# Attention softmax: one shift path for both layers, separate semaphores for maximum and shifted scores, and removal of unused names

A Trainium2 kernel in raw Bass, reviewed for correctness before it was run.

## The reference

~~~python
import numpy as np
import jax
import jax.numpy as jnp
def _softmax(x, axis=-1):
    return jax.nn.softmax(x, axis=axis)
def _gelu(x):
    return jax.nn.gelu(x, approximate=True)
def _silu(x):
    return jax.nn.silu(x)
def _sigmoid(x):
    return jax.nn.sigmoid(x)
def _layernorm(x, axis=-1, eps=1e-05):
    m = jnp.mean(x, axis=axis, keepdims=True)
    v = jnp.var(x, axis=axis, keepdims=True)
    return (x - m) / jnp.sqrt(v + eps)
def _scatter_add(tgt, idx, src, axis=0):
    return tgt.at[idx].add(src)
def _segment_sum(src, seg, n):
    return jax.ops.segment_sum(src, seg, n)
kernel_name = 'mk_flamingo_gated_d2_seqx_r4_f7f0a2'
def setup_inputs(seed: int=0):
    np.random.seed(seed)
    _w = jnp.asarray
    def _rec_inputs():
        import jax
        import jax.numpy as jnp
        _rk = jax.random.key(seed)
        x = 7.22e-05 + 1 * jax.random.normal(jax.random.fold_in(_rk, 1), (8, 256, 256), jnp.float32)
        _lenS = 256 - jax.random.randint(jax.random.fold_in(_rk, 7), (8,), 0, max(1, 256 // 4) + 1, jnp.int32)
        _lenS2 = 120 - jax.random.randint(jax.random.fold_in(_rk, 8), (8,), 0, max(1, 120 // 4) + 1, jnp.int32)
        _ctx_1024P = jax.random.normal(jax.random.fold_in(_rk, 11), (8, 16, 256), jnp.float32)
        _ctx_1024c = jax.random.dirichlet(jax.random.fold_in(_rk, 511), 0.3 * jnp.ones((16,), jnp.float32), (8, 120))
        _ctx_1024t = jnp.einsum('bsk,bkd->bsd', _ctx_1024c, _ctx_1024P)
        _ctx_1024t = _ctx_1024t * jax.lax.rsqrt(jnp.mean(jnp.square(_ctx_1024t)) + 1e-12) * 0.953939
        ctx_1024 = 4.13588e-05 + 0.999923 * (_ctx_1024t + 0.3 * jax.random.normal(jax.random.fold_in(_rk, 611), (8, 120, 256), jnp.float32))
        _validS = jnp.arange(256)[None, :] < _lenS[:, None]
        _validS2 = jnp.arange(120)[None, :] < _lenS2[:, None]
        _causal = jnp.tril(jnp.ones((256, 256), dtype=bool))
        mask_Bx1x1xS2_ff0 = jnp.where(jnp.ones((8, 1, 1, 120), dtype=bool), 0.0, -1000000000.0).astype(jnp.float32)
        _g = jax.random.normal(jax.random.fold_in(_rk, 9001), (2, 2), jnp.float32)
        _g = jnp.sign(_g) * jnp.maximum(jnp.abs(_g), 1.0) + (_g == 0) * 1.0
        g_xattn = _g[0]
        g_ffn = _g[1]
        return (x, ctx_1024, mask_Bx1x1xS2_ff0, g_xattn, g_ffn)
    x, ctx_1024, mask_Bx1x1xS2_ff0, g_xattn, g_ffn = _rec_inputs()
    def _L0_xattn_setup():
        import jax, jax.numpy as jnp
        import numpy as np
        D_MODEL = 256
        NUM_HEADS = 16
        DEPTH = D_MODEL // NUM_HEADS
        def _split_heads(x):
            B, S, _ = x.shape
            return x.reshape(B, S, NUM_HEADS, DEPTH).transpose(0, 2, 1, 3)
        key = jax.random.key(seed)
        ks = jax.random.split(key, 12)
        B, S = (4, 512)
        scale = 1.0 / np.sqrt(D_MODEL)
        inp = {'query': jax.random.normal(ks[0], (B, S, D_MODEL), dtype=jnp.float32), 'key': jax.random.normal(ks[1], (B, S, D_MODEL), dtype=jnp.float32), 'value': jax.random.normal(ks[2], (B, S, D_MODEL), dtype=jnp.float32), 'mask': jnp.zeros((B, 1, 1, S), dtype=jnp.float32), 'Wq': jax.random.normal(ks[3], (D_MODEL, D_MODEL), dtype=jnp.float32) * scale, 'bq': jnp.zeros((D_MODEL,), dtype=jnp.float32), 'Wk': jax.random.normal(ks[4], (D_MODEL, D_MODEL), dtype=jnp.float32) * scale, 'bk': jnp.zeros((D_MODEL,), dtype=jnp.float32), 'Wv': jax.random.normal(ks[5], (D_MODEL, D_MODEL), dtype=jnp.float32) * scale, 'bv': jnp.zeros((D_MODEL,), dtype=jnp.float32), 'Wo': jax.random.normal(ks[6], (D_MODEL, D_MODEL), dtype=jnp.float32) * scale, 'bo': jnp.zeros((D_MODEL,), dtype=jnp.float32)}
        return inp
    _L0_xattn_all = _L0_xattn_setup()
    _L0_xattn_in = {k: v for k, v in _L0_xattn_all.items() if k in ('Wq', 'bq', 'Wk', 'bk', 'Wv', 'bv', 'Wo', 'bo')}
    del _L0_xattn_all
    def _L0_ffn_setup():
        import jax, jax.numpy as jnp
        import numpy as np
        B, S, D = (4, 512, 256)
        E, K, I = (8, 2, 688)
        key = jax.random.key(seed)
        k0, k1, k2, k3, k4 = jax.random.split(key, 5)
        return {'x': jax.random.normal(k0, (B, S, D), jnp.float32), 'router_w': jax.random.normal(k1, (D, E), jnp.float32) * 0.02, 'w_gate': jax.random.normal(k2, (E, D, I), jnp.float32) * 0.02, 'w_up': jax.random.normal(k3, (E, D, I), jnp.float32) * 0.02, 'w_down': jax.random.normal(k4, (E, I, D), jnp.float32) * 0.02}
    _L0_ffn_all = _L0_ffn_setup()
    _L0_ffn_in = {k: v for k, v in _L0_ffn_all.items() if k in ('router_w', 'w_gate', 'w_up', 'w_down')}
    del _L0_ffn_all
    def _L1_xattn_setup():
        import jax, jax.numpy as jnp
        import numpy as np
        EMBED_DIM = 256
        NUM_HEADS = 16
        HEAD_DIM = EMBED_DIM // NUM_HEADS
        B, NQ, K = (2, 512, 512)
        key = jax.random.key(seed)
        ks = jax.random.split(key, 11)
        s = 1.0 / np.sqrt(EMBED_DIM)
        return {'Q_input': jax.random.normal(ks[0], (B, NQ, EMBED_DIM), jnp.float32), 'K_input': jax.random.normal(ks[1], (B, K, EMBED_DIM), jnp.float32), 'V_input': jax.random.normal(ks[2], (B, K, EMBED_DIM), jnp.float32), 'Wq': jax.random.normal(ks[3], (EMBED_DIM, EMBED_DIM), jnp.float32) * s, 'bq': jnp.zeros((EMBED_DIM,), jnp.float32), 'Wk': jax.random.normal(ks[4], (EMBED_DIM, EMBED_DIM), jnp.float32) * s, 'bk': jnp.zeros((EMBED_DIM,), jnp.float32), 'Wv': jax.random.normal(ks[5], (EMBED_DIM, EMBED_DIM), jnp.float32) * s, 'bv': jnp.zeros((EMBED_DIM,), jnp.float32), 'Wo': jax.random.normal(ks[6], (EMBED_DIM, EMBED_DIM), jnp.float32) * s, 'bo': jnp.zeros((EMBED_DIM,), jnp.float32)}
    _L1_xattn_all = _L1_xattn_setup()
    _L1_xattn_in = {k: v for k, v in _L1_xattn_all.items() if k in ('Wq', 'bq', 'Wk', 'bk', 'Wv', 'bv', 'Wo', 'bo')}
    del _L1_xattn_all
    def _L1_ffn_setup():
        import jax, jax.numpy as jnp
        import numpy as np
        B, T, C = (4, 512, 256)
        NUM_EXPERTS = 8
        TOP_K = 2
        D_EXPERT = 4 * C * TOP_K // NUM_EXPERTS
        key = jax.random.key(seed)
        k0, k1, k2, k3 = jax.random.split(key, 4)
        x = jax.random.normal(k0, (B, T, C), dtype=jnp.float32)
        router_w = jax.random.normal(k1, (NUM_EXPERTS, C), dtype=jnp.float32) * 0.02
        w1_all = jax.random.normal(k2, (NUM_EXPERTS, C, D_EXPERT), dtype=jnp.float32) * 0.02
        w2_all = jax.random.normal(k3, (NUM_EXPERTS, D_EXPERT, C), dtype=jnp.float32) * 0.02
        return {'x': x, 'router_w': router_w, 'w1_all': w1_all, 'w2_all': w2_all}
    _L1_ffn_all = _L1_ffn_setup()
    _L1_ffn_in = {k: v for k, v in _L1_ffn_all.items() if k in ('router_w', 'w1_all', 'w2_all')}
    del _L1_ffn_all
    return {'x': x, 'ctx_1024': ctx_1024, 'mask_Bx1x1xS2_ff0': mask_Bx1x1xS2_ff0, 'g_xattn': g_xattn, 'g_ffn': g_ffn, 'L0_xattn_Wq': _L0_xattn_in['Wq'], 'L0_xattn_bq': _L0_xattn_in['bq'], 'L0_xattn_Wk': _L0_xattn_in['Wk'], 'L0_xattn_bk': _L0_xattn_in['bk'], 'L0_xattn_Wv': _L0_xattn_in['Wv'], 'L0_xattn_bv': _L0_xattn_in['bv'], 'L0_xattn_Wo': _L0_xattn_in['Wo'], 'L0_xattn_bo': _L0_xattn_in['bo'], 'L0_ffn_router_w': _L0_ffn_in['router_w'], 'L0_ffn_w_gate': _L0_ffn_in['w_gate'], 'L0_ffn_w_up': _L0_ffn_in['w_up'], 'L0_ffn_w_down': _L0_ffn_in['w_down'], 'L1_xattn_Wq': _L1_xattn_in['Wq'], 'L1_xattn_bq': _L1_xattn_in['bq'], 'L1_xattn_Wk': _L1_xattn_in['Wk'], 'L1_xattn_bk': _L1_xattn_in['bk'], 'L1_xattn_Wv': _L1_xattn_in['Wv'], 'L1_xattn_bv': _L1_xattn_in['bv'], 'L1_xattn_Wo': _L1_xattn_in['Wo'], 'L1_xattn_bo': _L1_xattn_in['bo'], 'L1_ffn_router_w': _L1_ffn_in['router_w'], 'L1_ffn_w1_all': _L1_ffn_in['w1_all'], 'L1_ffn_w2_all': _L1_ffn_in['w2_all']}
def reference(x, ctx_1024, mask_Bx1x1xS2_ff0, g_xattn, g_ffn, L0_xattn_Wq, L0_xattn_bq, L0_xattn_Wk, L0_xattn_bk, L0_xattn_Wv, L0_xattn_bv, L0_xattn_Wo, L0_xattn_bo, L0_ffn_router_w, L0_ffn_w_gate, L0_ffn_w_up, L0_ffn_w_down, L1_xattn_Wq, L1_xattn_bq, L1_xattn_Wk, L1_xattn_bk, L1_xattn_Wv, L1_xattn_bv, L1_xattn_Wo, L1_xattn_bo, L1_ffn_router_w, L1_ffn_w1_all, L1_ffn_w2_all):
    import jax
    import jax.numpy as jnp
    def _L0_xattn_ref(query, key, value, mask, Wq, bq, Wk, bk, Wv, bv, Wo, bo):
        import jax, jax.numpy as jnp
        import numpy as np
        D_MODEL = 256
        NUM_HEADS = 16
        DEPTH = D_MODEL // NUM_HEADS
        def _split_heads(x):
            B, S, _ = x.shape
            return x.reshape(B, S, NUM_HEADS, DEPTH).transpose(0, 2, 1, 3)
        B, Sq, _ = query.shape
        q = _split_heads(query @ Wq + bq)
        k = _split_heads(key @ Wk + bk)
        v = _split_heads(value @ Wv + bv)
        logits = jnp.einsum('bhqd,bhkd->bhqk', q, k) / jnp.sqrt(jnp.float32(DEPTH))
        logits = logits + mask * -1000000000.0
        attn = jax.nn.softmax(logits, axis=-1)
        ctx = jnp.einsum('bhqk,bhkd->bhqd', attn, v)
        ctx = ctx.transpose(0, 2, 1, 3).reshape(B, Sq, D_MODEL)
        return ctx @ Wo + bo
    def _L0_ffn_ref(x, router_w, w_gate, w_up, w_down):
        import jax, jax.numpy as jnp
        import numpy as np
        B, S, D = (4, 512, 256)
        E, K, I = (8, 2, 688)
        orig_shape = x.shape
        d = orig_shape[-1]
        xf = x.reshape(-1, d)
        T = xf.shape[0]
        n_experts = router_w.shape[1]
        probs = jax.nn.softmax(xf @ router_w, axis=-1)
        w, idx = jax.lax.top_k(probs, K)
        w = w / (jnp.sum(w, axis=-1, keepdims=True) + 1e-06)
        combine = jnp.zeros((T, n_experts), xf.dtype).at[jnp.arange(T)[:, None], idx].add(w)
        out = jnp.zeros_like(xf)
        for e in range(n_experts):
            h = jax.nn.silu(xf @ w_gate[e]) * (xf @ w_up[e])
            out = out + combine[:, e:e + 1] * (h @ w_down[e])
        return out.reshape(orig_shape)
    def _L1_xattn_ref(Q_input, K_input, V_input, Wq, bq, Wk, bk, Wv, bv, Wo, bo):
        import jax, jax.numpy as jnp
        import numpy as np
        EMBED_DIM = 256
        NUM_HEADS = 16
        HEAD_DIM = EMBED_DIM // NUM_HEADS
        B, NQ, K = (2, 512, 512)
        b, n_q, _ = Q_input.shape
        k = K_input.shape[1]
        Q = Q_input @ Wq.T + bq
        Kp = K_input @ Wk.T + bk
        V = V_input @ Wv.T + bv
        Q = Q.reshape(b, n_q, NUM_HEADS, HEAD_DIM).transpose(0, 2, 1, 3)
        Kp = Kp.reshape(b, k, NUM_HEADS, HEAD_DIM).transpose(0, 2, 1, 3)
        V = V.reshape(b, k, NUM_HEADS, HEAD_DIM).transpose(0, 2, 1, 3)
        scores = jnp.einsum('bhqd,bhkd->bhqk', Q, Kp) / jnp.sqrt(jnp.float32(HEAD_DIM))
        weights = jax.nn.softmax(scores, axis=-1)
        attn = jnp.einsum('bhqk,bhkd->bhqd', weights, V)
        attn = attn.transpose(0, 2, 1, 3).reshape(b, n_q, EMBED_DIM)
        return attn @ Wo.T + bo
    def _L1_ffn_ref(x, router_w, w1_all, w2_all):
        import jax, jax.numpy as jnp
        import numpy as np
        B, T, C = (4, 512, 256)
        NUM_EXPERTS = 8
        TOP_K = 2
        D_EXPERT = 4 * C * TOP_K // NUM_EXPERTS
        b, t, c = x.shape
        x_flat = x.reshape(-1, c)
        router_logits = x_flat @ router_w.T
        top_k_logits, top_k_idx = jax.lax.top_k(router_logits, TOP_K)
        router_probs = jax.nn.softmax(top_k_logits, axis=-1)
        hidden = jnp.einsum('nc,ecd->ned', x_flat, w1_all)
        hidden = jnp.square(jax.nn.relu(hidden))
        out_all = jnp.einsum('ned,edc->nec', hidden, w2_all)
        sel = jnp.take_along_axis(out_all, top_k_idx[:, :, None], axis=1)
        out = jnp.sum(sel * router_probs[:, :, None], axis=1)
        return out.reshape(b, t, c)
    x = x + jnp.tanh(g_xattn[0]) * _L0_xattn_ref(_layernorm(x, axis=-1), ctx_1024, ctx_1024, mask_Bx1x1xS2_ff0, L0_xattn_Wq, L0_xattn_bq, L0_xattn_Wk, L0_xattn_bk, L0_xattn_Wv, L0_xattn_bv, L0_xattn_Wo, L0_xattn_bo)
    x = x + jnp.tanh(g_ffn[0]) * _L0_ffn_ref(_layernorm(x, axis=-1), L0_ffn_router_w, L0_ffn_w_gate, L0_ffn_w_up, L0_ffn_w_down)
    x = x + jnp.tanh(g_xattn[1]) * _L1_xattn_ref(_layernorm(x, axis=-1), ctx_1024, ctx_1024, L1_xattn_Wq, L1_xattn_bq, L1_xattn_Wk, L1_xattn_bk, L1_xattn_Wv, L1_xattn_bv, L1_xattn_Wo, L1_xattn_bo)
    x = x + jnp.tanh(g_ffn[1]) * _L1_ffn_ref(_layernorm(x, axis=-1), L1_ffn_router_w, L1_ffn_w1_all, L1_ffn_w2_all)
    return x
_drawn_inputs = setup_inputs
def setup_inputs(seed=0):
    import zlib
    import numpy as np
    out = dict(_drawn_inputs(seed))
    spreads = {'g_ffn': (-1.0, 0.6),
     'L0_xattn_bq': (0.0, 0.1),
     'L0_xattn_bk': (0.0, 0.1),
     'L0_xattn_bv': (0.0, 0.1),
     'L0_xattn_bo': (0.0, 0.1),
     'L1_xattn_bq': (0.0, 0.503),
     'L1_xattn_bk': (0.0, 0.8),
     'L1_xattn_bv': (0.0, 0.1),
     'L1_xattn_bo': (0.0, 0.1)}
    factors = {'L0_ffn_router_w': 6.125,
     'L0_ffn_w_gate': 5.259,
     'L0_ffn_w_up': 5.198,
     'L0_ffn_w_down': 5.203,
     'L1_ffn_router_w': 3.837,
     'L1_ffn_w1_all': 3.745,
     'L1_ffn_w2_all': 3.395}
    for name, (base, spread) in spreads.items():
        noise = np.random.default_rng([zlib.crc32(name.encode()), seed]).standard_normal(out[name].shape)
        drawn = base * np.exp(spread * noise) if base else spread * noise
        out[name] = jnp.asarray(drawn.astype(out[name].dtype))
    for name, factor in factors.items():
        out[name] = (out[name] * factor).astype(out[name].dtype)
    return out
~~~

## The kernel before

This version passed the check below.

Parts that the change does not touch are left out, as marked.

~~~python
from contextlib import ExitStack
import concourse.bass as bass
from concourse import mybir
F32 = mybir.dt.float32
BF16 = mybir.dt.bfloat16
I32 = mybir.dt.int32
U32 = mybir.dt.uint32
ALU = mybir.AluOpType
ACT = mybir.ActivationFunctionType
X = mybir.AxisListType.X
P = 128
NEG = -1000000000.0
def need(eng, sem, value):
    if not isinstance(value, int) or value > 0:
        eng.wait_ge(sem, value)
def apart(eng, passed, *waits):
    for sem, v in waits:
        need(eng, sem, v)
    if any(not isinstance(v, int) for _, v in waits):
        eng.sem_inc(passed, 1)
def flamingo_kernel(nc, x, ctx_rows, mask, g_xattn, g_ffn, attn_w, attn_b, router_w, experts, out):
    NB, S, D = x.shape
    K = ctx_rows.shape[1]
    H = 16
    DH = D // H
    HP = P // DH
    KT = D // P
    NT = NB * S // P
    QT = S // P
    NE = router_w[0].shape[1]
    TOPK = 2
    CH = 4 * K
    HID = [experts[0][0].shape[2], experts[1][0].shape[2]]
    KD = [-(-h // P) for h in HID]
    MAX_BLOCKS = (NT * P * TOPK + NE * (P - 1)) // P
    REGION = NT * P + P
    UPW = [2 * HID[0], HID[1]]
    EW = [KT * UPW[l] + KD[l] * D for l in range(2)]
    U3 = 3
    assert MAX_BLOCKS % U3 == 0 and QT == 2 and KT == 2
    xs_dram = nc.dram_tensor("xs_dram", [NE * REGION, D], F32, kind="Internal").ap()
    ys_dram = nc.dram_tensor("ys_dram", [MAX_BLOCKS * P, D], F32, kind="Internal").ap()
    es = ExitStack()
    with es:
        def sb(name, shape, dt=F32):
            return es.enter_context(nc.sbuf_tensor(name, shape, dt))
        def sem(name):
            return es.enter_context(nc.semaphore(name))
# ... lines 49 to 59 left out
        mask3 = sb("mask3", [P, NB, K], BF16)
        ctx_sb = sb("ctx_sb", [P, D])
        ctxT = sb("ctxT", [P, KT, K])
        kT = sb("kT", [P, KT, K])
# ... lines 64 to 69 left out
        rT = sb("rT", [P, KT, P])
        rsum = sb("rsum", [P, QT, H])
        rinv = sb("rinv", [P, QT, H])
        rinv16 = sb("rinv16", [P, H, DH])
# ... lines 74 to 76 left out
        share = sb("share", [P, 3968])
        s_sb = share[:, 0:2 * HP * K].rearrange("p (h n) -> p h n", h=2)
        kbd = share[:, 2 * HP * K:4 * HP * K].rearrange("p (m h k) -> p m h k", m=2, h=HP)
        xg = share[:, 0:768].rearrange("p (u d) -> p u d", u=U3)
        xgT = share[:, 768:1024].rearrange("p (k n) -> p k n", k=KT)
# ... lines 82 to 85 left out
        zrow = y_sb[:, 1, :]
        p_buf = w_all[:, (NE - 1) * EW[0]:(NE - 1) * EW[0] + 2 * H * K].rearrange("p (q n) -> p q n", q=2)
        yg = w_all[:, NE * EW[1]:NE * EW[1] + NB * QT * TOPK * D].rearrange("p (b t k d) -> p b t k d", b=NB, t=QT, k=TOPK)
        mask_bc = share[:, 0:NB * K].rearrange("p (b k) -> p b k", b=NB)
        mask_hi = share[:, NB * K:NB * K + NB * K // 2].bitcast(BF16).rearrange("p (b k) -> p b k", b=NB)
        spare = (NE - 1) * EW[0] + 2 * H * K
        xn2T = w_all[:, spare:spare + D].rearrange("p (k n) -> p k n", k=KT)
        assert 2 * H * K + D <= EW[0]
        mx = sb("mx", [P, 2, HP])
        neg_mx = sb("neg_mx", [P, HP])
        st1 = sb("st1", [P, QT, 6])
        mv1 = sb("mv1", [P, QT, 2])
        ve1 = sb("ve1", [P, QT])
        rstd1 = sb("rstd1", [P, QT])
        st2 = sb("st2", [P, QT, 6])
        mv2 = sb("mv2", [P, QT, 2])
        ve2 = sb("ve2", [P, QT])
        rstd2 = sb("rstd2", [P, QT])
        jc, be, sbx = (share[:, 2048 + n * MAX_BLOCKS:2048 + (n + 1) * MAX_BLOCKS] for n in range(3))
# ... lines 105 to 130 left out
        ident = sb("ident", [P, P])
        hmask = sb("hmask", [P, HP])
        tri = sb("tri", [P, P], BF16)
        ones = sb("ones", [P, P], BF16)
# ... lines 135 to 140 left out
        ps = es.enter_context(nc.psum_tensor("ps", [P, 8, 512], F32))
# ... lines 142 to 147 left out
        L_small1 = sem("layer1_small_loaded")
        L_ctx = sem("ctx_loaded")
        L_exp = sem("experts_loaded")
        L_xg = [sem(f"block_loaded{u}") for u in range(U3)]
# ... lines 152 to 158 left out
        C_v = sem("consts_vector")
        C_a = sem("gates_ready")
        C_q = sem("query_bias_ready")
        C_bo = sem("output_bias_ready")
        p_k, p_xnT, p_q, p_v, p_ctx = (sem(n) for n in ("k_psum", "xn1T_psum", "q_psum", "v_psum", "ctxT_psum"))
        p_s, p_t, p_pv, p_o = (sem(n) for n in ("scores_psum", "probsT_psum", "ctx_chunk_psum", "o_psum"))
        p_x2, p_lg, p_rk = (sem(n) for n in ("xn2T_psum", "logits_psum", "rank_psum"))
        a_k, a_xnT, a_q, a_ctx = (sem(n) for n in ("k_sb_ready", "xn1T_ready", "q_ready", "ctxT_ready"))
        a_t, a_exp, a_rt, a_x2, a_lg = (sem(n) for n in ("probsT_ready", "exp_ready", "rinvT_ready", "xn2T_ready", "logits_ready"))
        a_v, d_sub, d_c = (sem(n) for n in ("v_ready", "max_and_shift_step", "cT_ready"))
        d_o, d_st2, d_mv2, d_xn2 = (sem(n) for n in ("residual_ready", "stats2_ready", "meanvar2_ready", "xn2_ready"))
        d_st1, d_mv1, d_xn1 = (sem(n) for n in ("stats1_ready", "meanvar1_ready", "xn1_ready"))
        d_r1, d_mask, d_rk, d_slot, d_cum = (sem(n) for n in ("route_step", "mask_ready", "rank_read", "slots_ready", "cum_ready"))
        d_r2 = sem("route2_step")
        a_keep = sem("batch_kept")
        d_f = sem("final_route_step")
        d_sum, d_ri, a_re, p_rt = (sem(n) for n in ("sums_ready", "rinv_ready", "rinv_spread", "rinvT_psum"))
        d_m = sem("mask_split_step")
        d_tm = sem("top_max_ready")
        d_comb, d_c1, d_yn = (sem(n) for n in ("combined", "combine_step", "gather_index_ready"))
        g_kbd, g_ve2, g_rs2, g_ve1, g_rs1, g_vp = (sem(n) for n in (
            "kbd_ready", "vareps2", "rstd2_ready", "vareps1", "rstd1_ready", "vpad_ready"))
        f_cnt = sem("count_psum")
        f_exp = sem("top_exp_ready")
        b_x, b_up, b_h, b_hT, b_y = (sem(n) for n in ("blkT_psum", "up_psum", "h_used", "hT_psum", "y_psum"))
        e_x, e_act, e_hT, e_hTv, e_y, e_h = (sem(n) for n in ("blkT_ready", "act_ready", "hT_ready_a", "hT_ready_v", "y_ready", "h_ready"))
        g_z = sem("zeros_ready")
        g_bias = sem("bias_added")
        d_yi = sem("last_indices_ready")
        g_passed, d_passed = sem("pool_passed"), sem("vector_passed")
        block = es.enter_context(nc.Block())
        def run_steps(eng, l, step):
            step(-1, False, True, True, False)
            step(0, True, True, True, False)
            step(1, True, True, True, True)
            with eng.Fori(2, NB - 2) as b:
                step(b, True, True, True, True)
            step(NB - 2, True, True, False, True)
            step(NB - 1, True, False, False, True)
            step(NB, False, False, False, True)
        def run_blocks(eng, l, step):
            for j in range(U3 + 1):
                step(j, j % U3, (j - 1) // U3, j == 0, False)
            with eng.Fori(1, (MAX_BLOCKS - U3) // U3) as i:
                for u in range(U3):
                    step(U3 * i + (1 + u), (1 + u) % U3, i, False, False)
            for j in (MAX_BLOCKS - 2, MAX_BLOCKS - 1):
                step(j, j % U3, (j - 1) // U3, False, j == MAX_BLOCKS - 1)
        def direct(l, qt, h):
            return l == 1 and (qt, h) == (0, 1)
        UP = [[(0, 0, 344), (1, HID[0], 344), (2, 344, 344), (3, HID[0] + 344, 344)], [(0, 0, HID[1])]]
        DOWN = [[(c, min(P, HID[l] - c * P)) for c in range(KD[l])] for l in range(2)]
        def load_expert(eng, l, e):
            slot = w_all[:, bass.ds(e * EW[l], EW[l])]
            ups, down = experts[l][:-1], experts[l][-1]
            dst = slot[:, 0:KT * UPW[l]].rearrange("p (k n) -> p k n", k=KT)
            for i, w in enumerate(ups):
                eng.dma_start(dst[:, :, i * HID[l]:(i + 1) * HID[l]],
                              w[bass.ds(e, 1), :, :].rearrange("e (k p) n -> p (e k) n", p=P)).then_inc(L_exp, 16)
            full = HID[l] // P
            dst = slot[:, KT * UPW[l]:EW[l]].rearrange("p (c n) -> p c n", c=KD[l])
            eng.dma_start(dst[:, 0:full, :],
                          down[bass.ds(e, 1), 0:full * P, :].rearrange("e (c p) n -> p (e c) n", p=P)).then_inc(L_exp, 16)
            if HID[l] % P:
                eng.dma_start(dst[0:HID[l] % P, full, :],
                              down[bass.ds(e, 1), full * P:HID[l], :].rearrange("e p n -> p (e n)")).then_inc(L_exp, 16)
        @block.sync
        def _(sp):
            xv = x.rearrange("b (t p) d -> p (b t) d", p=P)
            def load_ctx(l, b):
                sp.dma_start(ctx_sb[0:K, :], ctx_rows[b % NB if isinstance(b, int) else b, :, :]).then_inc(L_ctx, 16)
            def load_att(l):
                for i in (1, 0, 2, 3):
                    sp.dma_start(w_att[:, i, :, :], attn_w[l][i].rearrange("(k p) n -> p k n", p=P)).then_inc(L_w, 16)
            sp.dma_start(x_sb[:, 0:2, :], xv[:, 0:2, :]).then_inc(L_x[0], 16)
            sp.dma_start(ctx_sb[0:K, :], ctx_rows[0, :, :]).then_inc(L_ctx, 16)
            load_att(0)
            q_b, k_b, v_b, o_b = attn_b[0]
            sp.dma_start(bo[:, 0, :], o_b.unsqueeze(0).to_broadcast([P, D])).then_inc(L_gates, 16)
            sp.dma_start(bv[:, 0, :], v_b.unsqueeze(0).to_broadcast([P, D])).then_inc(L_vr, 16)
# ... lines 239 to 247 left out
            for l in range(2):
                if l == 1:
                    sp.wait_ge(b_y, MAX_BLOCKS)
                    for e in range(NE):
                        load_expert(sp, 1, e)
                with sp.Fori(1, NB) as b:
                    sp.wait_ge(p_ctx, NB * l + b)
                    sp.dma_start(ctx_sb[0:K, :], ctx_rows[bass.ds(b, 1), :, :].rearrange("b k d -> (b k) d")).then_inc(L_ctx, 16)
                    if l == 0:
                        load_expert(sp, 0, b - 1)
                sp.wait_ge(p_ctx, NB * (l + 1))
                if l == 0:
                    sp.dma_start(ctx_sb[0:K, :], ctx_rows[0, :, :]).then_inc(L_ctx, 16)
                    sp.wait_ge(p_o, NT)
                    load_att(1)
# ... lines 263 to 270 left out
                def load_block(j, u):
                    J = MAX_BLOCKS * l + j
                    if not (isinstance(j, int) and j < U3):
                        sp.wait_ge(b_x, J - U3 + 1)
                    row = sp.value_load(xrow_i[0:1, bass.ds(j, 1)], min_val=0, max_val=NE * REGION - P)
                    sp.dma_start(xg[:, u, :], xs_dram[bass.ds(row, P), :]).then_inc(L_xg[u], 16)
# ... lines 277 to 294 left out
        def _(g):
# ... lines 296 to 304 left out
            g.affine_select(out=hmask[:], in_=hmask[:], compare_op=ALU.is_ge, fill=0.0, base=0,
                            pattern=[[-DH, HP]], channel_multiplier=1).then_inc(C_g, 1)
            g.wait_ge(C_g, 8)
            g.affine_select(out=hmask[:], in_=hmask[:], compare_op=ALU.is_ge, fill=0.0, base=DH - 1,
                            pattern=[[DH, HP]], channel_multiplier=-1).then_inc(C_g, 1)
            g.affine_select(out=tri[:], in_=tri[:], compare_op=ALU.is_ge, fill=0.0, base=-1,
                            pattern=[[1, P]], channel_multiplier=-1).then_inc(C_g, 1)
# ... lines 312 to 325 left out
            for l in range(2):
# ... lines 327 to 361 left out
                def step(b, cur, nxt, nn, prev):
                    B = NB * l + b
# ... lines 364 to 369 left out
                    if nxt:
                        g.wait_ge(a_v, B + 2)
                        g.wait_ge(*((L_vr, 32) if l == 0 else (L_small1, 80)))
                        if cur:
                            g.wait_ge(p_pv, 8 * B + 8)
# ... lines 375 to 379 left out
                    if nn:
                        ln1_rstd(B + 2)
                    if prev and not cur:
                        g.wait_ge(p_s, 4 * NB * (l + 1))
                        g.memset(zrow, 0.0).then_inc(g_z, 1)
                    if prev:
                        apart(g, g_passed, (a_keep, (NB - 1) * l + b if cur else 0), (d_slot, B))
                        rows = kept if cur else xn2
                        for t in range(2):
                            for k in range(TOPK):
# ... lines 390 to 406 left out
        def _(a):
# ... lines 408 to 413 left out
            for l in range(2):
                def ctx_evac(B):
                    a.wait_ge(p_ctx, B + 1)
                    if not (isinstance(B, int) and B == 0):
                        a.wait_ge(p_v, B)
                    a.copy(ctxT[:, :, :], ps[:, 7, 0:KT * K].rearrange("p (k n) -> p k n", k=KT)).then_inc(a_ctx, 1)
                def t_evac(U, c):
                    a.wait_ge(p_t, 4 * U + c + 1)
                    need(a, p_pv, 4 * U + c - 1)
                    a.copy(pT[0:K, c % 2, :], ps[0:K, 4 + c % 2, :]).then_inc(a_t, 1)
                def exp(U, qt, h):
                    a.wait_ge(d_sub, 4 * U + 2 * h + 2)
                    need(a, p_t, 4 * U - 4)
                    if direct(l, qt, h):
                        for n in range(HP):
                            c, col = 2 * h + n // 4, (n % 4) * K
                            i = a.activation(p_buf[:, qt, (h * HP + n) * K:(h * HP + n + 1) * K], ps[:, c, col:col + K], ACT.Exp,
                                             bias=neg_mx[:, n:n + 1], accum_out=rsum[:, qt, h * HP + n:h * HP + n + 1])
                        i.then_inc(a_exp, 1)
                        return
                    a.activation(p_buf[:, qt, h * HP * K:(h + 1) * HP * K], s_sb[:, h, :], ACT.Exp).then_inc(a_exp, 1)
                def x2_evac(U):
                    a.wait_ge(p_x2, U + 1)
                    need(a, p_lg, U)
                    a.copy(xn2T[:, :, :], ps[:, 7, 0:KT * P].rearrange("p (k n) -> p k n", k=KT)).then_inc(a_x2, 1)
                def lg_evac(U, B, qt):
                    a.wait_ge(p_lg, U + 1)
                    need(a, d_mask, B)
                    a.copy(logits[:, qt, :], ps[:, 7, 0:NE]).then_inc(a_lg, 1)
# ... lines 443 to 450 left out
                def v_evac(B):
                    a.wait_ge(p_v, B + 1)
                    need(a, g_vp, B)
                    a.copy(v_tmp[0:K, :], ps[0:K, 7, 0:D]).then_inc(a_v, 1)
                def rt_evac(U):
                    a.wait_ge(p_rt, U + 1)
                    need(a, d_c, U)
                    a.copy(rT[:, :, :], ps[:, 6, KT * P:2 * KT * P].rearrange("p (k q) -> p k q", k=KT)).then_inc(a_rt, 1)
                a.wait_ge(*((L_qk, 32) if l == 0 else (L_small1, 80)))
                a.mul(bq4[:, l, :], bq[:, l, :], 0.25).then_inc(C_q, 1)
                ctx_evac(NB * l)
# ... lines 462 to 464 left out
                def step(b, cur, nxt, nn, prev):
                    B = NB * l + b
                    U = 2 * B
# ... lines 468 to 471 left out
                    if nxt:
                        a.wait_ge(p_k, B + 2)
                        need(a, g_kbd, B + 1)
                        for m in range(KT):
                            i = a.activation(kT[:, m, :], ps[:, 7, m * K:(m + 1) * K], ACT.Identity, bias=bk[:, l, m:m + 1])
                        i.then_inc(a_k, 1)
                    if nxt and not cur:
                        v_evac(B + 1)
                        ctx_evac(B + 2)
# ... lines 481 to 535 left out
                a.wait_ge(d_f, 17 + 22 * l)
                a.activation(top8[:, :, :], top8[:, :, :], ACT.Exp).then_inc(f_exp, 1)
                def blk(j, u, i, first, last):
                    J = MAX_BLOCKS * l + j
                    nq = len(UP[l]) // 2 or 1
                    if l == 0:
                        for q in range(2):
                            a.wait_ge(b_up, 4 * j + 2 * q + 1)
                            need(a, e_h, 2 * j - 1 + q)
                            a.activation(act_sb[:, 344 * q:344 * q + 344], ps[:, 2 * q, 0:344], ACT.Silu).then_inc(e_act, 1)
                    else:
                        a.wait_ge(b_up, 4 * MAX_BLOCKS + j + 1)
                        a.wait_ge(e_h, 2 * MAX_BLOCKS + j)
                        a.activation(act_sb[:, 0:HID[1]], ps[:, 0, 0:HID[1]], ACT.Relu).then_inc(e_act, 1)
                    a.wait_ge(b_hT, 2 * j + 1 if l == 0 else 2 * MAX_BLOCKS + j + 1)
                    need(a, b_y, J)
                    n = min(4, KD[l])
                    a.copy(hT[:, 0:n, :], ps[:, 4, 0:n * P].rearrange("p (c n) -> p c n", c=n)).then_inc(e_hT, 1)
                run_blocks(a, l, blk)
        @block.vector
        def _(v):
# ... lines 557 to 566 left out
            for l in range(2):
                F = 22 * l
                def ln1_stats(B, b, loaded=None):
                    if loaded is not None:
                        v.wait_ge(loaded, 16)
                    for t in range(2):
                        v.bn_stats(st1[:, t, :], x_sb[:, 2 * b + t, :] if isinstance(b, int) else
                                   x_sb[:, bass.ds(2 * b + t, 1), :]).then_inc(d_st1, 1)
                    for t in range(2):
# ... lines 576 to 585 left out
                def combine(B, b, gathered, value, gb=0):
                    v.wait_ge(gathered, value)
                    for k in range(TOPK):
                        for t in range(2):
                            if k:
                                v.wait_ge(d_c1, 2 * B + t + 1)
                            xt = x_sb[:, bass.ds(2 * b + t, 1), :]
                            v.scalar_tensor_tensor(
                                out=xt, in0=yg[:, gb, t, k:k + 1, :], scalar=wcomb[:, bass.ds(2 * b + t, 1), k:k + 1].rearrange("p a b -> p (a b)"),
                                in1=xt, op0=ALU.mult, op1=ALU.add).then_inc(d_comb if k else d_c1, 1)
                def next_index(B, b):
                    apart(v, d_passed, (D_ga, 64 * B))
                    v.tensor_copy(ynow[:, :, :], yslot[:, bass.ds(2 * b, 2), :]).then_inc(d_yn, 1)
                def shift(U, qt, h):
                    v.wait_ge(p_s, 2 * U + h + 1)
                    sps = ps[:, 2 * h:2 * h + 2, 0:CH].rearrange("p c (h k) -> p c h k", h=4)
                    s4 = s_sb[:, h, :].rearrange("p (c h k) -> p c h k", c=2, h=4)
                    m4 = mx[:, h, :].rearrange("p (c h) -> p c h", c=2)
                    need(v, a_exp, 2 * U + h - 1)
                    if direct(l, qt, h):
                        v.tensor_reduce(neg_mx[:, :].rearrange("p (c h) -> p c h", c=2), sps, X, ALU.max,
                                        negate=True).then_inc(d_sub, 2)
                        return
                    v.tensor_reduce(m4, sps, X, ALU.max).then_inc(d_sub, 1)
                    v.wait_ge(d_sub, 4 * U + 2 * h + 1)
                    v.tensor_tensor(s4, sps, m4.unsqueeze(3).to_broadcast([P, 2, 4, K]),
                                    ALU.subtract).then_inc(d_sub, 1)
                def totals(U, qt):
                    v.wait_ge(a_exp, 2 * U + 2)
                    n = HP if direct(l, qt, 1) else H
                    v.tensor_reduce(rsum[:, qt, 0:n], p_buf[:, qt, 0:n * K].rearrange("p (h k) -> p h k", h=n), X,
                                    ALU.add).then_inc(d_sum, 1)
                    v.wait_ge(d_sum, U + 1)
                    need(v, a_re, U - 1)
                    v.reciprocal(rinv[:, qt, :], rsum[:, qt, :]).then_inc(d_ri, 1)
                def divide(U):
                    v.wait_ge(p_pv, 4 * U + 4)
                    v.wait_ge(a_rt, U + 1)
                    need(v, p_o, U)
                    v.tensor_tensor(cT[:, :, :], ps[:, 6, 0:KT * P].rearrange("p (k q) -> p k q", k=KT), rT[:, :, :],
                                    ALU.mult).then_inc(d_c, 1)
                def residual(U, T, B, qt):
                    v.wait_ge(p_o, U + 1)
# ... lines 629 to 644 left out
                def route1(B, b):
                    apart(v, d_passed, (a_lg, 2 * B + 2))
                    for t in range(2):
                        v.max(topnow[:, t, :], logits[:, t, :]).then_inc(d_r1, 1)
                    for t in range(2):
                        apart(v, d_passed, (d_r1, 7 * B + t + 1))
# ... lines 651 to 676 left out
                if l == 1:
                    next_index(0, 0)
                    combine(0, 0, D_ga, 64)
                    v.wait_ge(d_comb, 2)
                ln1_stats(NB * l, 0, L_x[0] if l == 0 else None)
                if l == 0:
                    v.wait_ge(L_mask, 16)
# ... lines 684 to 692 left out
                def step(b, cur, nxt, nn, prev):
                    B = NB * l + b
                    U = 2 * B
                    if nn and l == 1:
                        next_index(b + 2, b + 2)
                    if cur:
                        divide(U)
                        totals(U + 1, 1)
                    if nxt:
                        shift(U + 2, 0, 0)
                    if prev:
                        route1(B - 1, b - 1)
                    if cur:
                        residual(U, 2 * b, B, 0)
                    if nxt:
                        shift(U + 2, 0, 1)
                    if cur:
                        ln2_apply(U, 2 * b, B, 0)
                    if prev:
                        route2(B - 1, b - 1)
                    if cur:
                        divide(U + 1)
                    if nn:
                        if l == 1:
                            combine(b + 2, b + 2, D_ga, 64 * (b + 3))
                            apart(v, d_passed, (d_comb, 2 * (b + 2) + 2))
                        if l == 0 and not cur:
                            v.wait_ge(L_x[1], 16)
                        if l == 0 and cur and not prev:
                            v.wait_ge(L_x[2], 16)
                            v.wait_ge(L_x[3], 16)
                        ln1_stats(B + 2, b + 2)
                    if nxt:
                        shift(U + 3, 1, 0)
                    if nn:
                        ln1_apply(B + 2, b + 2)
                    if cur:
                        residual(U + 1, 2 * b + 1, B, 1)
                    if nxt:
                        totals(U + 2, 0)
                        shift(U + 3, 1, 1)
                    if cur:
                        ln2_apply(U + 1, 2 * b + 1, B, 1)
                run_steps(v, l, step)
                bc = lambda t, n: t.unsqueeze(1).to_broadcast([P, n, NE])
                v.wait_ge(d_r1, 7 * NB * (l + 1))
                v.tensor_copy(zsum[:, :], top8[:, :, 0]).then_inc(d_tm, 1)
                v.wait_ge(f_cnt, l + 1)
                v.tensor_copy(cnt[:, :], ps[:, 7, 0:NE]).then_inc(d_f, 1)
                v.wait_ge(d_f, F + 1)
# ... lines 743 to 765 left out
                v.wait_ge(d_f, F + 11)
                v.tensor_reduce(sbx[:, :], cj, X, ALU.max).then_inc(d_f, 1)
                v.wait_ge(d_f, F + 12)
                v.tensor_tensor(jc[:, :], jc[:, :], sbx[:, :], ALU.subtract).then_inc(d_f, 1)
# ... lines 770 to 792 left out
                def blk(j, u, i, first, last):
                    J = MAX_BLOCKS * l + j
                    if first:
                        x_evac(J, j)
                    if l == 0:
                        for q in range(2):
                            v.wait_ge(e_act, 2 * j + q + 1)
                            v.wait_ge(b_up, 4 * j + 2 * q + 2)
                            need(v, b_hT, 2 * j)
                            v.tensor_tensor(h_sb[:, 344 * q:344 * q + 344], act_sb[:, 344 * q:344 * q + 344],
                                            ps[:, 2 * q + 1, 0:344], ALU.mult).then_inc(e_h, 1)
                    else:
                        v.wait_ge(e_act, 2 * MAX_BLOCKS + j + 1)
                        v.wait_ge(b_hT, 2 * MAX_BLOCKS + j)
                        v.tensor_tensor(h_sb[:, 0:HID[1]], act_sb[:, 0:HID[1]], act_sb[:, 0:HID[1]], ALU.mult).then_inc(e_h, 1)
                    if not last:
# ... lines 809 to 811 left out
                    if l == 0:
                        v.wait_ge(b_hT, 2 * j + 2)
                        need(v, b_y, j)
                        v.tensor_copy(hT[:, 4, :], ps[:, 5, 0:P])
# ... lines 816 to 819 left out
                def x_evac(J, j):
                    v.wait_ge(b_x, J + 1)
                    need(v, b_up, 4 * j if l == 0 else 4 * MAX_BLOCKS + j)
                    v.tensor_copy(xgT[:, :, :], ps[:, 7, 0:KT * P].rearrange("p (k n) -> p k n", k=KT)).then_inc(e_x, 1)
                def y_evac(J, u, i):
                    v.wait_ge(b_y, J + 1)
                    need(v, D_y[u], 16 * i + 16 * (MAX_BLOCKS // U3) * l)
                    v.tensor_copy(y_sb[:, u, :], ps[:, 6, 0:D]).then_inc(e_y, 1)
# ... lines 828 to 831 left out
                v.wait_ge(C_v, 3 + 6 * l + 2)
                v.scalar_tensor_tensor(out=zsum[:, :], in0=zsum[:, :], scalar=1e-6 if l == 0 else 0.0, in1=wcomb[:, :, 0],
                                       op0=ALU.mult, op1=ALU.add).then_inc(C_v, 1)
                v.wait_ge(C_v, 3 + 6 * l + 3)
# ... lines 836 to 845 left out
        def _(t):
            t.wait_ge(C_g, 14)
            for l in range(2):
                def ctx_t(B):
                    t.wait_ge(L_ctx, 16 * (B + 1))
                    for k in range(KT):
                        i = t.transpose(ps[:, 7, k * K:(k + 1) * K], ctx_sb[0:K, k * P:(k + 1) * P], ident[0:K, 0:K])
                    i.then_inc(p_ctx, 1)
                def k_proj(B):
# ... lines 855 to 873 left out
                                         start=(k == 0), stop=(k == KT - 1))
                    i.then_inc(p_q, 1)
                def v_proj(B):
                    for k in range(KT):
                        i = t.matmul(ps[0:K, 7, 0:D], ctxT[:, k, :], w_att[:, 2, k, :], start=(k == 0), stop=(k == KT - 1))
                    i.then_inc(p_v, 1)
                def score(b, U, qt, c):
                    h = c // 2
                    if c % 2 == 0:
                        if direct(l, 1 - qt, h):
                            need(t, a_exp, 2 * U + h - 1)
                        else:
                            need(t, d_sub, 4 * U + 2 * h - 2)
                    if l == 0:
                        t.matmul(ps[:, c, 0:CH].rearrange("p (h k) -> p h k", h=4), ones[0:96, :],
                                 mask3[0:96, bass.ds(b, 1), :].to_broadcast([96, 4, K]), start=True, stop=False)
                    i = t.matmul(ps[:, c, 0:CH], qT[:, h, qt * P:(qt + 1) * P],
                                 kbd[:, h, 4 * (c % 2):4 * (c % 2) + 4, :], start=(l == 1), stop=True)
                    if c % 2 == 1:
                        i.then_inc(p_s, 1)
                def probs_t(U, qt, c):
                    if c % 2 == 0:
                        t.wait_ge(a_exp, 2 * U + c // 2 + 1)
                    need(t, a_t, 4 * U + c - 1)
                    for h in range(4):
                        i = t.transpose(ps[0:K, 4 + c % 2, h * P:(h + 1) * P],
                                        p_buf[:, qt, (4 * c + h) * K:(4 * c + h + 1) * K], ident[:, :])
                    i.then_inc(p_t, 1)
                def values(U, B, c):
                    t.wait_ge(a_t, 4 * U + c + 1)
                    if c == 0:
                        t.wait_ge(g_vp, B + 1)
                        need(t, d_c, U)
                    for h4 in range(4):
                        h = 4 * c + h4
                        g4 = (h % HP) // 2
                        i = t.matmul(ps[32 * g4:32 * g4 + 32, 6, (h // HP) * P:(h // HP + 1) * P], v_pad[0:K, h, :],
                                     pT[0:K, c % 2, h4 * P:(h4 + 1) * P], start=(h % 2 == 0), stop=(h % 2 == 1))
                    i.then_inc(p_pv, 1)
                def rinv_t(U):
                    t.wait_ge(a_re, U + 1)
                    need(t, a_rt, U)
                    for k in range(KT):
                        i = t.transpose(ps[:, 6, (KT + k) * P:(KT + k + 1) * P],
                                        rinv16[:, k * HP:(k + 1) * HP, :].rearrange("p h d -> p (h d)"), ident[:, :])
                    i.then_inc(p_rt, 1)
                def out_proj(U):
                    t.wait_ge(d_c, U + 1)
                    for k in range(KT):
                        i = t.matmul(ps[:, 7, 0:D], cT[:, k, :], w_att[:, 3, k, :], start=(k == 0), stop=(k == KT - 1))
# ... lines 924 to 934 left out
                def ranks(B):
                    t.wait_ge(d_mask, B + 1)
                    need(t, d_cum, 2 * B)
                    t.matmul(ps[:, 7, 0:NE], tri[:, :], maskb[:, 0, :], start=True, stop=False)
                    t.matmul(ps[:, 7, 0:NE], ones[:, :], cumb[:, :], start=False, stop=True)
                    t.matmul(ps[:, 7, NE:2 * NE], tri[:, :], maskb[:, 1, :], start=True, stop=False)
                    t.matmul(ps[:, 7, NE:2 * NE], ones[:, :], maskb[:, 0, :], start=False, stop=False)
                    t.matmul(ps[:, 7, NE:2 * NE], ones[:, :], cumb[:, :], start=False, stop=True).then_inc(p_rk, 1)
                if l == 1:
                    t.wait_ge(e_x, MAX_BLOCKS)
                    t.wait_ge(e_y, MAX_BLOCKS)
                t.wait_ge(L_w, 64 * (l + 1))
                t.wait_ge(*((L_vr, 32) if l == 0 else (L_small1, 80)))
                ctx_t(NB * l)
                def step(b, cur, nxt, nn, prev):
                    B = NB * l + b
                    U = 2 * B
# ... lines 952 to 957 left out
                    if nxt and not cur:
                        t.wait_ge(a_k, B + 2)
                        v_proj(B + 1)
                        t.wait_ge(a_v, B + 2)
                        ctx_t(B + 2)
                        t.wait_ge(a_ctx, B + 3)
# ... lines 964 to 1018 left out
                    if nxt:
                        score(b + 1, U + 2, 0, 2)
                        score(b + 1, U + 2, 0, 3)
                        t.wait_ge(a_v, B + 2)
                    if cur:
                        out_proj(U)
# ... lines 1025 to 1060 left out
                t.wait_ge(d_rk, NB * (l + 1))
                t.matmul(ps[:, 7, 0:NE], ones[:, :], cumb[:, :], start=True, stop=True).then_inc(f_cnt, 1)
                t.wait_ge(d_f, 16 + 22 * l)
                t.wait_ge(L_exp, 16 * (4 * NE if l == 0 else 4 * NE + 2 * NE))
                def block_t(j, u, i):
                    J = MAX_BLOCKS * l + j
                    t.wait_ge(L_xg[u], 16 * i + (16 + 16 * (MAX_BLOCKS // U3) * l))
                    need(t, e_x, J)
                    for k in range(KT):
                        i = t.transpose(ps[:, 7, k * P:(k + 1) * P], xg[:, u, k * P:(k + 1) * P], ident[:, :])
                    i.then_inc(b_x, 1)
                def up(j, off):
                    J = MAX_BLOCKS * l + j
                    t.wait_ge(e_x, J + 1)
                    for n, (bank, col, w) in enumerate(UP[l]):
# ... lines 1076 to 1079 left out
                        for k in range(KT):
                            i = t.matmul(ps[:, bank, 0:w], xgT[:, k, :], w_all[:, bass.ds(off + (k * UPW[l] + col), w)],
                                         start=(k == 0), stop=(k == KT - 1))
                        i.then_inc(b_up, 1)
                def h_t(j):
                    if l == 0:
# ... lines 1086 to 1090 left out
                    for c, r in DOWN[l]:
                        if c == 4:
                            i.then_inc(b_hT, 1)
                            need(t, e_hTv, j)
                        i = t.transpose(ps[0:r, 4 + c // 4, (c % 4) * P:(c % 4 + 1) * P], h_sb[:, c * P:c * P + r], ident[:, :])
                    i.then_inc(b_hT, 1)
                def down(j, off):
                    J = MAX_BLOCKS * l + j
# ... lines 1099 to 1102 left out
                    for c, r in DOWN[l]:
                        i = t.matmul(ps[:, 6, 0:D], hT[0:r, c, :], w_all[0:r, bass.ds(off + (KT * UPW[l] + c * D), D)],
                                     start=(c == 0), stop=(c == KD[l] - 1))
                    i.then_inc(b_y, 1)
                block_t(0, 0, 0)
                def weights(j):
# ... lines 1109 to 1127 left out
def kernel(**inputs):
# ... lines 1129 to 1133 left out
    def dram(name, a):
        a = np.ascontiguousarray(a)
        arrays[name] = a
        return nc.dram_tensor(name, a.shape, mybir.dt.from_np(a.dtype), kind="ExternalInput").ap()
    I = {k: np.asarray(v) for k, v in inputs.items()}
# ... lines 1139 to 1150 left out
    out = nc.dram_tensor("out", x.shape, F32, kind="ExternalOutput").ap()
# ... lines 1152 to 1156 left out
~~~

## The change

The change gives both layers the same softmax. Vector takes the row maximum from PSUM, writes the shifted scores to `s_sb`, and Scalar exponentiates from there. The layer-1 special case, which exponentiated one half straight from PSUM with a bias and an accumulated sum, goes away together with `neg_mx` and `direct`. The shared counter `d_sub` is split into `d_max` and `d_sub`, so each counts one per half-unit and the wait values become simpler. The unused `b_h` and `load_ctx` are also dropped.

~~~diff
--- before.py
+++ after.py
@@ -91,9 +91,8 @@
         spare = (NE - 1) * EW[0] + 2 * H * K
         xn2T = w_all[:, spare:spare + D].rearrange("p (k n) -> p k n", k=KT)
         assert 2 * H * K + D <= EW[0]
         mx = sb("mx", [P, 2, HP])
-        neg_mx = sb("neg_mx", [P, HP])
         st1 = sb("st1", [P, QT, 6])
         mv1 = sb("mv1", [P, QT, 2])
         ve1 = sb("ve1", [P, QT])
         rstd1 = sb("rstd1", [P, QT])
@@ -164,9 +163,9 @@
         p_s, p_t, p_pv, p_o = (sem(n) for n in ("scores_psum", "probsT_psum", "ctx_chunk_psum", "o_psum"))
         p_x2, p_lg, p_rk = (sem(n) for n in ("xn2T_psum", "logits_psum", "rank_psum"))
         a_k, a_xnT, a_q, a_ctx = (sem(n) for n in ("k_sb_ready", "xn1T_ready", "q_ready", "ctxT_ready"))
         a_t, a_exp, a_rt, a_x2, a_lg = (sem(n) for n in ("probsT_ready", "exp_ready", "rinvT_ready", "xn2T_ready", "logits_ready"))
-        a_v, d_sub, d_c = (sem(n) for n in ("v_ready", "max_and_shift_step", "cT_ready"))
+        a_v, d_max, d_sub, d_c = (sem(n) for n in ("v_ready", "max_ready", "shifted_ready", "cT_ready"))
         d_o, d_st2, d_mv2, d_xn2 = (sem(n) for n in ("residual_ready", "stats2_ready", "meanvar2_ready", "xn2_ready"))
         d_st1, d_mv1, d_xn1 = (sem(n) for n in ("stats1_ready", "meanvar1_ready", "xn1_ready"))
         d_r1, d_mask, d_rk, d_slot, d_cum = (sem(n) for n in ("route_step", "mask_ready", "rank_read", "slots_ready", "cum_ready"))
         d_r2 = sem("route2_step")
@@ -179,9 +178,9 @@
         g_kbd, g_ve2, g_rs2, g_ve1, g_rs1, g_vp = (sem(n) for n in (
             "kbd_ready", "vareps2", "rstd2_ready", "vareps1", "rstd1_ready", "vpad_ready"))
         f_cnt = sem("count_psum")
         f_exp = sem("top_exp_ready")
-        b_x, b_up, b_h, b_hT, b_y = (sem(n) for n in ("blkT_psum", "up_psum", "h_used", "hT_psum", "y_psum"))
+        b_x, b_up, b_hT, b_y = (sem(n) for n in ("blkT_psum", "up_psum", "hT_psum", "y_psum"))
         e_x, e_act, e_hT, e_hTv, e_y, e_h = (sem(n) for n in ("blkT_ready", "act_ready", "hT_ready_a", "hT_ready_v", "y_ready", "h_ready"))
         g_z = sem("zeros_ready")
         g_bias = sem("bias_added")
         d_yi = sem("last_indices_ready")
@@ -203,10 +202,8 @@
                 for u in range(U3):
                     step(U3 * i + (1 + u), (1 + u) % U3, i, False, False)
             for j in (MAX_BLOCKS - 2, MAX_BLOCKS - 1):
                 step(j, j % U3, (j - 1) // U3, False, j == MAX_BLOCKS - 1)
-        def direct(l, qt, h):
-            return l == 1 and (qt, h) == (0, 1)
         UP = [[(0, 0, 344), (1, HID[0], 344), (2, 344, 344), (3, HID[0] + 344, 344)], [(0, 0, HID[1])]]
         DOWN = [[(c, min(P, HID[l] - c * P)) for c in range(KD[l])] for l in range(2)]
         def load_expert(eng, l, e):
             slot = w_all[:, bass.ds(e * EW[l], EW[l])]
@@ -224,10 +221,8 @@
                               down[bass.ds(e, 1), full * P:HID[l], :].rearrange("e p n -> p (e n)")).then_inc(L_exp, 16)
         @block.sync
         def _(sp):
             xv = x.rearrange("b (t p) d -> p (b t) d", p=P)
-            def load_ctx(l, b):
-                sp.dma_start(ctx_sb[0:K, :], ctx_rows[b % NB if isinstance(b, int) else b, :, :]).then_inc(L_ctx, 16)
             def load_att(l):
                 for i in (1, 0, 2, 3):
                     sp.dma_start(w_att[:, i, :, :], attn_w[l][i].rearrange("(k p) n -> p k n", p=P)).then_inc(L_w, 16)
             sp.dma_start(x_sb[:, 0:2, :], xv[:, 0:2, :]).then_inc(L_x[0], 16)
@@ -421,17 +416,10 @@
                     a.wait_ge(p_t, 4 * U + c + 1)
                     need(a, p_pv, 4 * U + c - 1)
                     a.copy(pT[0:K, c % 2, :], ps[0:K, 4 + c % 2, :]).then_inc(a_t, 1)
                 def exp(U, qt, h):
-                    a.wait_ge(d_sub, 4 * U + 2 * h + 2)
+                    a.wait_ge(d_sub, 2 * U + h + 1)
                     need(a, p_t, 4 * U - 4)
-                    if direct(l, qt, h):
-                        for n in range(HP):
-                            c, col = 2 * h + n // 4, (n % 4) * K
-                            i = a.activation(p_buf[:, qt, (h * HP + n) * K:(h * HP + n + 1) * K], ps[:, c, col:col + K], ACT.Exp,
-                                             bias=neg_mx[:, n:n + 1], accum_out=rsum[:, qt, h * HP + n:h * HP + n + 1])
-                        i.then_inc(a_exp, 1)
-                        return
                     a.activation(p_buf[:, qt, h * HP * K:(h + 1) * HP * K], s_sb[:, h, :], ACT.Exp).then_inc(a_exp, 1)
                 def x2_evac(U):
                     a.wait_ge(p_x2, U + 1)
                     need(a, p_lg, U)
@@ -595,26 +583,21 @@
                                 in1=xt, op0=ALU.mult, op1=ALU.add).then_inc(d_comb if k else d_c1, 1)
                 def next_index(B, b):
                     apart(v, d_passed, (D_ga, 64 * B))
                     v.tensor_copy(ynow[:, :, :], yslot[:, bass.ds(2 * b, 2), :]).then_inc(d_yn, 1)
-                def shift(U, qt, h):
+                def shift(U, h):
                     v.wait_ge(p_s, 2 * U + h + 1)
                     sps = ps[:, 2 * h:2 * h + 2, 0:CH].rearrange("p c (h k) -> p c h k", h=4)
                     s4 = s_sb[:, h, :].rearrange("p (c h k) -> p c h k", c=2, h=4)
                     m4 = mx[:, h, :].rearrange("p (c h) -> p c h", c=2)
                     need(v, a_exp, 2 * U + h - 1)
-                    if direct(l, qt, h):
-                        v.tensor_reduce(neg_mx[:, :].rearrange("p (c h) -> p c h", c=2), sps, X, ALU.max,
-                                        negate=True).then_inc(d_sub, 2)
-                        return
-                    v.tensor_reduce(m4, sps, X, ALU.max).then_inc(d_sub, 1)
-                    v.wait_ge(d_sub, 4 * U + 2 * h + 1)
+                    v.tensor_reduce(m4, sps, X, ALU.max).then_inc(d_max, 1)
+                    v.wait_ge(d_max, 2 * U + h + 1)
                     v.tensor_tensor(s4, sps, m4.unsqueeze(3).to_broadcast([P, 2, 4, K]),
                                     ALU.subtract).then_inc(d_sub, 1)
                 def totals(U, qt):
                     v.wait_ge(a_exp, 2 * U + 2)
-                    n = HP if direct(l, qt, 1) else H
-                    v.tensor_reduce(rsum[:, qt, 0:n], p_buf[:, qt, 0:n * K].rearrange("p (h k) -> p h k", h=n), X,
+                    v.tensor_reduce(rsum[:, qt, :], p_buf[:, qt, :].rearrange("p (h k) -> p h k", h=H), X,
                                     ALU.add).then_inc(d_sum, 1)
                     v.wait_ge(d_sum, U + 1)
                     need(v, a_re, U - 1)
                     v.reciprocal(rinv[:, qt, :], rsum[:, qt, :]).then_inc(d_ri, 1)
@@ -698,15 +681,15 @@
                     if cur:
                         divide(U)
                         totals(U + 1, 1)
                     if nxt:
-                        shift(U + 2, 0, 0)
+                        shift(U + 2, 0)
                     if prev:
                         route1(B - 1, b - 1)
                     if cur:
                         residual(U, 2 * b, B, 0)
                     if nxt:
-                        shift(U + 2, 0, 1)
+                        shift(U + 2, 1)
                     if cur:
                         ln2_apply(U, 2 * b, B, 0)
                     if prev:
                         route2(B - 1, b - 1)
@@ -722,16 +705,16 @@
                             v.wait_ge(L_x[2], 16)
                             v.wait_ge(L_x[3], 16)
                         ln1_stats(B + 2, b + 2)
                     if nxt:
-                        shift(U + 3, 1, 0)
+                        shift(U + 3, 0)
                     if nn:
                         ln1_apply(B + 2, b + 2)
                     if cur:
                         residual(U + 1, 2 * b + 1, B, 1)
                     if nxt:
                         totals(U + 2, 0)
-                        shift(U + 3, 1, 1)
+                        shift(U + 3, 1)
                     if cur:
                         ln2_apply(U + 1, 2 * b + 1, B, 1)
                 run_steps(v, l, step)
                 bc = lambda t, n: t.unsqueeze(1).to_broadcast([P, n, NE])
@@ -879,12 +862,9 @@
                     i.then_inc(p_v, 1)
                 def score(b, U, qt, c):
                     h = c // 2
                     if c % 2 == 0:
-                        if direct(l, 1 - qt, h):
-                            need(t, a_exp, 2 * U + h - 1)
-                        else:
-                            need(t, d_sub, 4 * U + 2 * h - 2)
+                        need(t, d_sub, 2 * U + h - 1)
                     if l == 0:
                         t.matmul(ps[:, c, 0:CH].rearrange("p (h k) -> p h k", h=4), ones[0:96, :],
                                  mask3[0:96, bass.ds(b, 1), :].to_broadcast([96, 4, K]), start=True, stop=False)
                     i = t.matmul(ps[:, c, 0:CH], qT[:, h, qt * P:(qt + 1) * P],
~~~

## The check

The check is the build for the chip, then a run in the instruction-level simulator with its race detector on. The run must end, and the outputs must be finite and agree with the reference within bounds. The ways it can end:

A. it passes
B. a data race: two accesses to the same memory (SBUF, PSUM or DRAM) that nothing orders, a PSUM bank conflict among them
C. a semaphore race: a wait that different increments can meet, or an increment or clear that is not ordered with a wait and can change what the wait sees
D. deadlock or hang: instructions wait on each other for ever, whether the build finds the cycle, the simulator stops, or the run times out
E. NaN or inf turns up in an output or on the way
F. wrong values: finite, but they differ from the reference by more than the check allows
G. a read of memory that was never written or still holds another tile's data, or an access out of bounds
H. the build refuses the kernel: no space, an operand or instruction that the hardware rules do not allow, or a check of the builder such as low-precision accumulation
I. the chip stops the program with an error

## The review, before the run

**Counts.** The old `d_sub` rose by two per (U, h), so the half was finished at 4U+2h+2. Now `d_max` and `d_sub` each rise by one, and the half is finished at 2U+h+1.
- `exp` waits `a.wait_ge(d_sub, 2 * U + h + 1)`, which is exactly its own subtract.
- `score` uses `need(t, d_sub, 2 * U + h - 1)`. The half (U-1, h) ends at 2(U-1)+h+1 = 2U+h-1, so the banks 2h and 2h+1 have been read before PE overwrites them. For U=0 the values are -1 and 0, and `need` skips both.
- `shift` waits `d_max >= 2U+h+1`, met by the reduce just before it.
- Vector alone increments both semaphores, in order. Each ends at 64 over 32 units, so no other increment can satisfy a wait early.

**`s_sb[:, h, :]`.** `need(v, a_exp, 2 * U + h - 1)` holds the writer until exp(U-1, h) has read it. This wait stood ahead of the old special case, so Vector gains no cross-engine wait.

**`mx[:, h, :]`.** The reduce of U follows exp(U-1, h), which followed the subtract of U-1 that read `mx`. The overwrite is ordered.

**`share` at the start of layer 1.** This is the new traffic. shift(16, 1) now writes `share[960:1920]`, where the first write of layer 1 used to be (17, 1). That range held layer-0 block buffers.
- PE reads of those buffers precede the scores counted by `p_s` = 34.
- Vector had already waited for Scalar's activation writes.
- Vector runs `combine(0, 0, D_ga, 64)` first. That gather reads the finished block rows, so the stores out of `y_sb` should be complete.
- shift(16, 0) already wrote the neighbouring half at an earlier point.

**End of layer.** The last unit, 31, has qt=1 and took the shift path before too. `zrow`, still guarded by `p_s`, meets the same last accesses as in layer 0, which passed.

**`p_buf` and `rsum`.** `totals` waits `a_exp >= 2U+2`, so both halves are written. `p_buf[:, qt, :]` has H*K = 1920 columns and splits evenly into 16 by 120. `rsum` now has Vector as its only writer, and the full 16 columns are written before `reciprocal`. exp(U) overwrites `p_buf` only after `p_t >= 4U-4` and after a shift that follows totals(U-2) in Vector order. Layer 0 already ran this way.

**PSUM.** Scalar no longer reads banks 2 and 3 for the scores. PE replaces a wait on `a_exp` with an earlier one on `d_sub`, which covers the only remaining reader, Vector. The subtract has one PSUM input and one SBUF input, which the Trainium skill's PSUM page permits.

**Deadlock.** PE's wait is weaker than before, and Scalar's stands for the same event. Vector's wait on `d_max` is met by its preceding instruction. There is no new cycle.

**Call sites and names.** All four `shift` calls drop `qt`; `exp` keeps its signature. Every visible use of `direct` and `neg_mx` is gone. All 16 context loads are visible without `load_ctx`: 1+7+1+7. No visible line uses `b_h`: reuse of `h_sb` is guarded by `b_hT`. The semaphore total is unchanged, and SBUF shrinks by 32 bytes per partition, which keeps alignment.

**Numerics.** Subtracting the maximum before `Exp` and reducing in fp32 is the layer-0 method. It is mathematically equal to the bias form, and there is no overflow.

**Least trusted place.** The omitted lines could hold a stale `d_sub` threshold at the old scale, which would hang, or a leftover removed name, which would stop the build. Each consumer that needs `d_sub` is visible and converted, so this is a small risk.

Chances: A 93%, B 2%, C 1%, D 1.5%, E 0.3%, F 0.7%, G 0.5%, H 0.8%, I 0.2%.

Forecast: A

## The result

The version passed the check.

## Which parts matter

Each of these was run through the same check:

- the change without its part at lines 183 to 208 (from `b_x, b_up, b_h, b_hT, b_y = (sem(n) for n in ("blkT_psum", "up_psum", `) of the kernel before: passed the check

## Why

The change holds because every consumer of the split counter moved to the new scale, and because the path that layer 1 now takes was already used by layer 0.

**The counter.** Before, each half-unit added two to `d_sub`. Now its reduce adds one to `d_max` and its subtract adds one to `d_sub`, so half (U, h) is finished at 2U+h+1.
- Scalar waits on `a.wait_ge(d_sub, 2 * U + h + 1)`, its own half.
- PE waits on `need(t, d_sub, 2 * U + h - 1)`, which is half (U-1, h). Within a layer, that is the last reader of the scores in the two banks it overwrites.
- At the layer boundary, U=16 and h=1 ask for 32, which is exactly half (15, 1). Between the layers the expert blocks use these banks too, and this count says nothing of their readers; PE's waits on `e_x` and `e_y` at `MAX_BLOCKS`, which the change leaves alone, stand there.

Two slips would have hung, neither run. With `4 * U + 2 * h + 2` kept in `exp`, half (0, 1) would need `d_sub` at 4, and only `shift(1, 1)` brings it there. In Vector's code `totals` of unit 0 stands before that shift, and it waits for `a_exp` at 2. Scalar and Vector would wait for each other.

With `4 * U + 2 * h - 2` kept in `score`, unit 1, h=1 would also need 4. The shift that brings it there first waits for `p_s` from that same score.

**`mx`.** The subtract reads what the reduce just wrote on the same engine. `v.wait_ge(d_max, 2 * U + h + 1)` orders the pair. The next overwrite of `mx[:, h, :]` follows `need(v, a_exp, 2 * U + h - 1)`, and that exponential had waited for the subtract. Dropping the `d_max` wait would have left the read unordered (not run).

**`s_sb` and `share`.** The same `a_exp` wait keeps Vector from overwriting scores that Scalar still reads. The new write at the start of layer 1 is half (16, 1), in columns 960 to 1919 of `share`. `xgT` ends at column 1024, so the two overlap. PE's reads of `xgT` precede the layer-1 scores in its program, and the shift waits for `p_s` at 34. `xg` ends at column 768, below that range. The offsets of the remaining block buffers and some of the waits around their stores are in lines left out, so their ordering rests on the pass.

**`p_buf` and `rsum`.** `totals` waits for `a_exp` at 2U+2, so both halves of `p_buf[:, qt, :]` are written before all sixteen sums are taken. The accumulated sum is gone, so the full-width reduce is necessary. Keeping only the first eight heads for the first unit of each layer-1 batch would have left half of `rsum[:, 0, :]` stale from layer 0 (not run).

**PSUM.** In layer 1, for h=1 of the second unit of a batch, PE's wait moved from Scalar's exponential to Vector's subtract. This is safe only because Scalar no longer reads the scores in those banks. Keeping the direct read with the new wait would have let PE overwrite banks under Scalar (not run).

**Removed names.** The run that kept `b_h` and `direct` passed too. It shows that removing them is not what makes the kernel pass, and that one more semaphore still fits. No run isolates the counter split or the removal of the direct path, so the account of those rests on reading together with the pass of the whole.

## On a chip

The Trainium skill's page on ScalarE's activation LUTs reports up to 165 ULP for `exp` measured on the chip over inputs in [1, 2), and up to 187 computed from the tables over [-10, 10]. Whether the single path is faster or slower there is not shown by anything printed above.

## The review in hindsight

The forecast was right. The deciding step was the count: half (U, h) ends at 2U+h+1, and from that the review checked `exp`, `score` and `shift` one by one, the first units included. It also found the new traffic in the change, the earlier layer-1 write to `share[960:1920]`, instead of treating layer 1 as already covered by layer 0.

One step there was softer than the rest: the stores out of `y_sb` "should be complete". Both the offset of `y_sb` and the order of the gather's issue lie in lines left out, so the printed code could not close it; the pass did. The remark that no visible line uses `b_h` is borne out by the changed version, which dropped the name and still built and passed.

## What to carry to other kernels

When a semaphore that counted two steps is split into two that count one each, recompute every wait on it from the event it stands for, and test the first unit, the last unit and the layer boundary with numbers. When a special case is removed, look for storage that the special case left untouched and that the common path now writes earlier. When a wait moves to an earlier event, confirm that the later reader it used to protect is really gone.
